# A change to a kernel

A Trainium2 kernel in Tile for eight cores. Each change is traced through the code before it is run; then its result is given, and at the end why.

## The inputs

From the reference program:

~~~python
kernel_name = 'mk_macaron_d1_jaxref_r8_591c04'
~~~

The reference program's inputs, by name, type and shape, before any split over the cores:

~~~text
L0_attn_x: bfloat16 [4, 512, 128]
L0_attn_Wa: bfloat16 [128, 16]
L0_attn_ba: bfloat16 [16]
L0_attn_We: bfloat16 [128, 16]
L0_attn_be: bfloat16 [16]
L0_attn_Wi: bfloat16 [128, 128]
L0_attn_Wo: bfloat16 [128, 128]
L0_attn_Wv: bfloat16 [128, 128]
L0_attn_Wout: bfloat16 [128, 128]
L0_attn_chi: bfloat16 [16]
L0_attn_beta_p: bfloat16 [16]
L0_attn_iv_p: bfloat16 [16]
L0_attn_ov_p: bfloat16 [16]
L0_ffn_gate_w: bfloat16 [128, 8]
L0_ffn_Wg: bfloat16 [8, 128, 256]
L0_ffn_Wu: bfloat16 [8, 128, 256]
L0_ffn_Wd: bfloat16 [8, 256, 128]
~~~

## The kernel

This version passes the check below. Lines that stand in the diff are not repeated here, as marked.

~~~python
import numpy as np
import concourse.bass as bass
import concourse.tile as tile
from concourse import mybir
from concourse.libnrt import (
    PhysicalAddress,
    get_dma_mask_from_physical,
    logical_to_physical_core_id,
    TRN2_NUM_CORES_PER_NODE as NODE,
)
BF = mybir.dt.bfloat16
F16 = mybir.dt.float16
F32 = mybir.dt.float32
# ... lines 14 to 32 stand in the diff
    for j in p:
        c16[j, 2, j ^ 4] = -1.0 if j % 8 < 4 else 1.0
    return c32, c16
def kernel(tc, ins, outs):
# ... lines 37 to 56 stand in the diff
    c16_d = nc.inline_tensor(c16_np, name="c16")
    with (
# ... lines 59 to 87 stand in the diff
        wv = cp.tile([128, 160], BF, name="wv")
        nc.sync.dma_start(out=wv[:, 0:128], in_=ins["L0_attn_Wv"][:, :])
        nc.sync.dma_start(out=wv[:, 128:144], in_=ins["L0_attn_We"][:, :])
        nc.sync.dma_start(out=wv[:, 144:160], in_=ins["L0_attn_Wa"][:, :])
# ... lines 92 to 98 stand in the diff
        for i, nm in enumerate(["L0_attn_beta_p", "L0_attn_iv_p", "L0_attn_ov_p", "L0_attn_chi"]):
            src = ins[nm][:].unsqueeze(1).unsqueeze(2).to_broadcast([16, 8, 1])
            nc.sync.dma_start(out=prm[:, i : i + 1], in_=src)
        id32 = c32[:, 0:128]
# ... lines 103 to 172 stand in the diff
                    T.matmul(lg[:, 8 * t : 8 * t + 8], lhsT=x32[:, t * 128 : (t + 1) * 128], rhs=gw[:],
                             start=True, stop=True)
                mx = wp.tile([128, 2], F32, name="mx" + nm)
                lgv = lg[:, 0:16].rearrange("p (t e) -> p t e", e=8)
                V.tensor_reduce(out=mx[:], in_=lgv, op=ALU.max, axis=AX, negate=True)
# ... lines 178 to 270 stand in the diff
                pv = ps[:, 0 : 2 * n].rearrange("p (t n) -> p t n", n=n)
                for t in range(2):
                    T.matmul(pv[:, t], lhsT=src[:, t * 128 : (t + 1) * 128], rhs=wv[:, 0:n], start=True, stop=False)
                    T.matmul(pv[:, t], lhsT=onesrow[:], rhs=brow[:, 0:n], start=False, stop=True)
                ez = wp.tile([128, 2, n - 128], F32, name=f"ez{i}")
                S.activation(out=ez[:], in_=pv[:, :, 128:n], func=AF.Exp, scale=-1.0)
# ... lines 277 to 343 stand in the diff
~~~

## The check

Each version is built for the chip and then run in the instruction-level simulator with its race detector on. The run must end, and the outputs must be finite and agree with the reference within bounds. A version can fail by a data race, a semaphore race, a deadlock, NaN or inf, wrong values, a read of memory that it has not written, or a refusal by the build. The simulator fills memory that was never written with NaN and refuses most reads of bytes that still belong to an earlier tile. Tile gives a tile its slot at its first write; tiles of one tag take their slots in the order in which the code first writes them, while other ready work may be reordered; a deadlock over slots is found when the kernel is built.

## Change 1, to the kernel above

~~~diff
--- before.py
+++ after.py
@@ -14,19 +14,18 @@
 ALU = mybir.AluOpType
 AF = mybir.ActivationFunctionType
 AX = mybir.AxisListType.X
-N_ROUNDS = 6
+N_ROUNDS = 5
 FAN = 17
 def input_shard_spec():
     return {"L0_attn_x": (("core_a", "core_b"), "hbm", None)}
 def _consts():
-    c32 = np.zeros((128, 128 + 8 + 8 + 8), np.float32)
+    p = np.arange(128)
+    c32 = np.zeros((128, 128 + 8 + 8 * N_ROUNDS), np.float32)
     c32[:, :128] = np.eye(128)
-    p = np.arange(128)
     for r in range(N_ROUNDS):
-        c32[:, 128 + r] = (p % 16 + 1) * float(FAN) ** -(r + 1)
-    for e in range(8):
-        c32[e * 16, 136 + e] = 1.0
-    c32[:, 144] = -0.5
+        step = float(FAN) ** -(r + 1)
+        c32[:, 128 + r] = -(p % 16 + 1) * step
+        c32[p, 136 + 8 * r + p // 16] = step
     c16 = np.zeros((128, 3, 128), np.float16)
     c16[:, 0] = np.eye(128)
     c16[:, 1] = (p[:, None] // 16 == p[None, :] // 16)
@@ -37,20 +36,20 @@
     nc = tc.nc
     out = outs[0]
     V, S, T, G = nc.vector, nc.scalar, nc.tensor, nc.gpsimd
-    def peer_send(cc, dst, src, sem, xor=1):
+    ET = mybir.EngineType
+    def route(arm, rank):
+        node = arm.logical - arm.logical % 8
+        pd = logical_to_physical_core_id((node + rank) % NODE, arm.node_id_4, trn_type="TRN2")
+        pa = PhysicalAddress.from_phys(pd, node_id=arm.node_id_4)
+        return pa, get_dma_mask_from_physical(arm.pa.phys, pd)
+    def peer_send(cc, dst, src, sem):
         n = None
-        for arm in tc.SwitchCoreId([mybir.EngineType.Pool], n=4 * NODE):
-            me = arm.logical % 8
-            peer = (arm.logical - me + (me ^ xor)) % NODE
-            pd = logical_to_physical_core_id(peer, arm.node_id_4, trn_type="TRN2")
-            pa = PhysicalAddress.from_phys(pd, node_id=arm.node_id_4)
-            mask = get_dma_mask_from_physical(arm.pa.phys, pd)
+        for arm in tc.SwitchCoreId([ET.Pool], n=4 * NODE):
+            pa, mask = route(arm, arm.logical % 8 ^ 1)
             k = bin(mask).count("1")
             assert n in (None, k)
             n = k
-            cc.remote_dma(
-                dst, src, remote_sem=sem, pid=pa.pnc, routing_id=pa.rid, dma_engine_mask=mask
-            )
+            cc.remote_dma(dst, src, remote_sem=sem, pid=pa.pnc, routing_id=pa.rid, dma_engine_mask=mask)
         cc.wait_inc(sem, n, acquire=[dst])
     c32_np, c16_np = _consts()
     c32_d = nc.inline_tensor(c32_np, name="c32")
@@ -59,29 +58,31 @@
         tc.sbuf_pool(name="const", bufs=1) as cp,
         tc.sbuf_pool(name="work", bufs=1) as wp,
         tc.sbuf_pool(name="rot", bufs=3) as rp,
-        tc.psum_pool(name="psA", bufs=3) as pA,
+        tc.psum_pool(name="psA", bufs=2) as pA,
+        tc.psum_pool(name="psB", bufs=1) as pB,
         tc.psum_pool(name="psM", bufs=2) as pM,
     ):
+        wrm = cp.tile([128, 512], BF, name="wrm")
+        V.memset(wrm[:], 0.0)
+        S.preload_act_table_set("natural_log_exp_and_others")
         xb = cp.tile([128, 2, 128], BF, name="xb")
-        nc.sync.dma_start(out=xb[:], in_=ins["L0_attn_x"][0].rearrange("(c p) d -> p c d", p=128))
-        c32 = cp.tile([128, 152], F32, name="c32s")
-        nc.sync.dma_start(out=c32[:], in_=c32_d[:, :])
-        c16 = cp.tile([128, 3, 128], F16, name="c16s")
-        nc.sync.dma_start(out=c16[:], in_=c16_d[:, :, :])
+        nc.sync.dma_start(out=xb[:], in_=ins["L0_attn_x"][0].rearrange("(p c) d -> p c d", c=2))
+        c32 = cp.tile([128, 136 + 8 * N_ROUNDS], F32, name="c32s")
+        nc.scalar.dma_start(out=c32[:], in_=c32_d[:, :])
         gwb = cp.tile([128, 8], BF, name="gwb")
-        nc.scalar.dma_start(out=gwb[:], in_=ins["L0_ffn_gate_w"][:, :])
+        nc.sync.dma_start(out=gwb[:], in_=ins["L0_ffn_gate_w"][:, :])
         wg = cp.tile([128, 8, 256], BF, name="wg")
         wu = cp.tile([128, 8, 256], BF, name="wu")
         wd = cp.tile([128, 8, 2, 128], BF, name="wd")
-        for q in range(2):
+        c16 = cp.tile([128, 3, 128], F16, name="c16s")
+        def load_experts(q):
             es = slice(4 * q, 4 * q + 4)
-            nc.scalar.dma_start(out=wg[:, es], in_=ins["L0_ffn_Wg"][es].rearrange("e d i -> d e i"))
+            nc.sync.dma_start(out=wg[:, es], in_=ins["L0_ffn_Wg"][es].rearrange("e d i -> d e i"))
             nc.sync.dma_start(out=wu[:, es], in_=ins["L0_ffn_Wu"][es].rearrange("e d i -> d e i"))
-        for q in range(2):
-            es = slice(4 * q, 4 * q + 4)
-            nc.scalar.dma_start(
-                out=wd[:, es], in_=ins["L0_ffn_Wd"][es].rearrange("e (p h) d -> p e h d", h=2)
-            )
+            nc.sync.dma_start(out=wd[:, es], in_=ins["L0_ffn_Wd"][es].rearrange("e (p h) d -> p e h d", h=2))
+        load_experts(0)
+        nc.sync.dma_start(out=c16[:], in_=c16_d[:, :, :])
+        load_experts(1)
         wqk = cp.tile([128, 2, 128], BF, name="wqk")
         nc.sync.dma_start(out=wqk[:, 0], in_=ins["L0_attn_Wi"][:, :])
         nc.sync.dma_start(out=wqk[:, 1], in_=ins["L0_attn_Wo"][:, :])
@@ -92,7 +93,7 @@
         wo = cp.tile([128, 128], BF, name="wo")
         nc.sync.dma_start(out=wo[:], in_=ins["L0_attn_Wout"][:, :])
         brow = cp.tile([1, 160], BF, name="brow")
-        V.memset(brow[:], 0.0)
+        G.memset(brow[:], 0.0)
         nc.sync.dma_start(out=brow[:, 128:144], in_=ins["L0_attn_be"][:].unsqueeze(0))
         nc.sync.dma_start(out=brow[:, 144:160], in_=ins["L0_attn_ba"][:].unsqueeze(0))
         prm = cp.tile([128, 4], BF, name="prm")
@@ -103,70 +104,51 @@
         id16 = c16[:, 0]
         blk = c16[:, 1]
         gw = cp.tile([128, 8], F32, name="gw")
-        V.tensor_copy(gw[:], gwb[:])
-        ones32 = cp.tile([128, 128], F32, name="ones32")
-        G.memset(ones32[:], 1.0)
         onesrow = cp.tile([1, 128], BF, name="onesrow")
         G.memset(onesrow[:], 1.0)
-        mhalf = c32[:, 144:145].to_broadcast([128, 2])
+        eps = cp.tile([128, 1], F32, name="eps")
+        G.memset(eps[:], 1e-5)
         wqkz = cp.tile([128, 2, 16, 32], BF, name="wqkz")
         G.memset(wqkz[:], 0.0)
-        G.tensor_copy(wqkz[:, :, :, 0:8], wqk[:].rearrange("p a (h i) -> p a h i", i=8))
-        sg = cp.tile([128, 4], F32, name="sgp")
-        S.activation(out=sg[:, 0:3], in_=prm[:, 0:3], func=AF.Exp, scale=-1.0)
-        S.activation(out=sg[:, 3:4], in_=prm[:, 3:4], func=AF.Tanh)
-        V.tensor_scalar(out=sg[:, 0:3], in0=sg[:, 0:3], scalar1=1.0, scalar2=None, op0=ALU.add)
-        V.reciprocal(sg[:, 0:3], sg[:, 0:3])
-        gain = cp.tile([128, 1], F32, name="gain")
-        V.tensor_mul(gain[:], sg[:, 1:2], sg[:, 2:3])
-        V.tensor_mul(gain[:], gain[:], sg[:, 3:4])
-        ang = cp.tile([128, 2], F32, name="ang")
-        V.tensor_scalar(out=ang[:, 0:1], in0=sg[:, 0:1], scalar1=-float(np.pi), scalar2=float(np.pi / 2),
-                        op0=ALU.mult, op1=ALU.add)
-        V.tensor_scalar(out=ang[:, 1:2], in0=sg[:, 0:1], scalar1=float(np.pi), scalar2=None, op0=ALU.mult)
-        cs = cp.tile([128, 2], F32, name="cs")
-        S.activation(out=cs[:], in_=ang[:], func=AF.Sin)
-        V.tensor_scalar(out=cs[:], in0=cs[:], scalar1=gain[:], scalar2=None, op0=ALU.mult)
-        rot = cp.tile([128, 128], F16, name="rotm")
-        V.tensor_scalar(out=rot[:], in0=c16[:, 2], scalar1=cs[:, 1:2], scalar2=None, op0=ALU.mult)
-        V.scalar_tensor_tensor(out=rot[:], in0=id16, scalar=cs[:, 0:1], in1=rot[:], op0=ALU.mult, op1=ALU.add)
-        wop = pM.tile([128, 512], F32, name="m", tag="m")
-        T.matmul(wop[:, 0:128], lhsT=rot[:], rhs=wo[:], start=True, stop=True)
-        woutp = cp.tile([128, 128], F16, name="woutp")
-        V.tensor_copy(woutp[:], wop[:, 0:128])
+        va = [wp.tile([128, 2, 16, 10], F16, name=f"va{i}") for i in range(2)]
+        for i in range(2):
+            G.memset(va[i][:, :, :, 9:10], 1.0)
         affo = [wp.tile([128, 2, 8], F32, name=f"affo{i}") for i in range(2)]
         xTo = wp.tile([128, 256], F16, name="xTo")
         gath = wp.tile([128, 8, 256], BF, name="gath")
-        xr = wp.tile([128, 2, 128], F32, name="x0")
-        V.tensor_copy(xr[:], xb[:])
+        V.memzero(gath[:])
         with tc.collective(
             replica_groups=[list(range(8))],
             shared_outs=[affo[0][:], affo[1][:], xTo[:], gath[:]],
             sems=4,
-        ) as cc:
+        ) as cc, tc.manual_schedule(engines={ET.PE, ET.Activation, ET.DVE, ET.Pool}):
+            wps = pM.tile([128, 512], F32, name="m", tag="m")
+            for _ in range(12):
+                T.matmul(wps[:], lhsT=wrm[:, 0:128], rhs=wrm[:], start=True, stop=True)
             def layernorm_T(x, nm, want32):
                 st = wp.tile([128, 2, 6], F32, name="st" + nm)
                 mv = wp.tile([128, 2, 2], F32, name="mv" + nm)
                 rs = wp.tile([128, 2], F32, name="rs" + nm)
                 for t in range(2):
                     V.bn_stats(st[:, t], x[:, t])
+                for t in range(2):
                     V.bn_aggr(mv[:, t], st[:, t])
-                V.tensor_scalar(out=rs[:], in0=mv[:, :, 1], scalar1=1e-5, scalar2=None, op0=ALU.add)
-                G.tensor_tensor(out=rs[:], in0=rs[:], in1=mhalf, op=ALU.pow)
+                S.activation(out=rs[:], in_=mv[:, :, 1], func=AF.Ln, bias=eps[:])
+                S.activation(out=rs[:], in_=rs[:], func=AF.Exp, scale=-0.5)
                 xn = wp.tile([128, 2, 128], F32, name="xn" + nm)
                 ps = pM.tile([128, 512], F32, name="m", tag="m")
                 for t in range(2):
                     V.tensor_scalar(out=xn[:, t], in0=x[:, t], scalar1=mv[:, t, 0:1], scalar2=rs[:, t : t + 1],
                                     op0=ALU.subtract, op1=ALU.mult)
                     T.transpose(ps[:, t * 128 : (t + 1) * 128], xn[:, t], id32)
-                x16 = wp.tile([128, 256], F16, name="x16" + nm)
-                V.tensor_copy(x16[:], ps[:, 0:256])
                 x32 = None
                 if want32:
                     x32 = wp.tile([128, 256], F32, name="x32" + nm)
                     S.copy(x32[:], ps[:, 0:256])
+                x16 = wp.tile([128, 256], F16, name="x16" + nm)
+                V.tensor_copy(x16[:], ps[:, 0:256])
                 return x16, x32
-            def ffn(x, nm, ao, sem):
+            def ffn(x, nm, ao, sem, after_silu):
                 x16, x32 = layernorm_T(x, nm, True)
                 lg = pM.tile([128, 512], F32, name="m", tag="m")
                 for t in range(2):
@@ -178,93 +160,169 @@
                 aff = wp.tile([128, 2, 8], F32, name="aff" + nm)
                 den = wp.tile([128, 2], F32, name="den" + nm)
                 for t in range(2):
-                    S.activation(out=aff[:, t], in_=lgv[:, t], func=AF.Exp, bias=mx[:, t : t + 1],
-                                 accum_out=den[:, t : t + 1])
+                    S.activation(out=aff[:, t], in_=lgv[:, t], func=AF.Exp, bias=mx[:, t : t + 1])
+                S.preload_act_table(AF.Silu)
+                V.tensor_reduce(out=den[:], in_=aff[:], op=ALU.add, axis=AX)
                 V.reciprocal(den[:], den[:])
                 V.tensor_tensor(out=aff[:], in0=aff[:], in1=den[:].unsqueeze(2).to_broadcast([128, 2, 8]), op=ALU.mult)
                 peer_send(cc, ao[:], aff[:], sem)
-                y = wp.tile([128, 2, 8, 128], F16, name="y" + nm)
-                yp = None
-                for e in range(8):
-                    gu = pA.tile([128, 2, 2, 256], F32, name="a", tag="a")
+                rep = wp.tile([128, 4, 8, 16], F32, name="rep" + nm)
+                V.tensor_copy(rep[:, 0:2], aff[:].unsqueeze(3).to_broadcast([128, 2, 8, 16]))
+                y = wp.tile([128, 2, 128, 8], F16, name="y" + nm)
+                gus, yps, hs = {}, {}, {}
+                def pe_gu(e):
+                    gus[e] = gu = pA.tile([128, 2, 2, 256], F32, name="a", tag="a")
                     for k, w in enumerate((wg, wu)):
                         for hf in range(2):
                             T.matmul(gu[:, k, hf], lhsT=w[:, e, hf::2], rhs=x16[:], start=True, stop=True)
+                def silu_h(e):
                     sl = rp.tile([128, 2, 256], F16, name="sl")
-                    S.activation(out=sl[:], in_=gu[:, 0], func=AF.Silu)
-                    h = rp.tile([128, 2, 256], F16, name="h")
-                    V.tensor_tensor(out=h[:], in0=sl[:], in1=gu[:, 1], op=ALU.mult)
+                    S.activation(out=sl[:], in_=gus[e][:, 0], func=AF.Silu)
+                    hs[e] = rp.tile([128, 2, 256], F16, name="h")
+                    V.tensor_tensor(out=hs[e][:], in0=sl[:], in1=gus[e][:, 1], op=ALU.mult)
+                def pe_y(e):
                     if e % 2 == 0:
-                        yp = pM.tile([128, 2, 2, 128], F32, name="m", tag="m")
+                        yps[e // 2] = pB.tile([128, 2, 2, 128], F32, name="yp", tag="y")
                     for t in range(2):
                         for hf in range(2):
-                            T.matmul(yp[:, t, e % 2], lhsT=h[:, hf, t * 128 : (t + 1) * 128], rhs=wd[:, e, hf],
+                            T.matmul(yps[e // 2][:, e % 2, t], lhsT=hs[e][:, hf, t * 128 : (t + 1) * 128], rhs=wd[:, e, hf],
                                      start=(hf == 0), stop=(hf == 1))
-                    if e % 2 == 1:
-                        S.copy(y[:, :, e - 1 : e + 1], yp[:])
-                rep = wp.tile([128, 4, 8, 16], F32, name="rep" + nm)
-                V.tensor_copy(rep[:, 0:2], aff[:].unsqueeze(3).to_broadcast([128, 2, 8, 16]))
-                V.tensor_copy(rep[:, 2:4], ao[:].unsqueeze(3).to_broadcast([128, 2, 8, 16]))
-                at = pM.tile([128, 512], F32, name="m", tag="m")
-                for t in range(4):
-                    T.transpose(at[:, t * 128 : (t + 1) * 128], rep[:, t].rearrange("p e j -> p (e j)"), id32)
-                affT = wp.tile([128, 512], F32, name="affT" + nm)
-                V.tensor_copy(affT[:], at[:])
-                lo = wp.tile([128, N_ROUNDS + 1], F32, name="lo" + nm)
-                thr = wp.tile([128, N_ROUNDS + 1], F32, name="thr" + nm)
-                bas = wp.tile([128, N_ROUNDS + 1], F32, name="bas" + nm)
+                def y_out(q):
+                    S.copy(y[:, :, :, 2 * q : 2 * q + 2].rearrange("p t d e -> p e t d"), yps[q][:])
+                lo = wp.tile([128, N_ROUNDS], F32, name="lo" + nm)
+                thr = wp.tile([128, N_ROUNDS], F32, name="thr" + nm)
+                bas = wp.tile([128, N_ROUNDS], F32, name="bas" + nm)
                 cnt = wp.tile([128, N_ROUNDS], F32, name="cnt" + nm)
-                ind = wp.tile([128, N_ROUNDS], F16, name="ind" + nm)
+                ind = wp.tile([128, N_ROUNDS], F32, name="ind" + nm)
+                ind16 = wp.tile([128, N_ROUNDS], F16, name="ind16" + nm)
                 junk = wp.tile([128, 512], BF, name="junk" + nm)
-                V.memset(lo[:, 0:1], 0.0)
-                jv = lambda r: c32[:, 128 + r : 129 + r]
-                for r in range(N_ROUNDS):
-                    step = float(FAN) ** -(r + 1)
-                    th = jv(0) if r == 0 else thr[:, r : r + 1]
-                    V.tensor_scalar(out=junk[:], in0=affT[:], scalar1=th, scalar2=0.0, op0=ALU.is_ge, op1=ALU.add,
-                                    accum_out=cnt[:, r : r + 1])
-                    V.tensor_scalar(out=ind[:, r : r + 1], in0=cnt[:, r : r + 1], scalar1=127.5, scalar2=None, op0=ALU.is_ge)
-                    jp = pM.tile([128, 512], F32, name="m", tag="m")
-                    T.matmul(jp[:, 0:1], lhsT=blk, rhs=ind[:, r : r + 1], start=True, stop=True)
-                    if r + 1 < N_ROUNDS:
-                        V.tensor_tensor(out=bas[:, r : r + 1], in0=lo[:, r : r + 1], in1=jv(r + 1), op=ALU.add)
+                G.memset(lo[:, 0:1], 0.0)
+                njv = lambda r: c32[:, 128 + r : 129 + r]
+                G.tensor_tensor(out=bas[:, 0:1], in0=lo[:, 0:1], in1=njv(1), op=ALU.add)
+                at = pB.tile([128, 512], F32, name="at", tag="at")
+                def rep_T(k):
+                    for t in (2 * k, 2 * k + 1):
+                        T.transpose(at[:, t * 128 : (t + 1) * 128], rep[:, t].rearrange("p e j -> p (e j)"), id32)
+                def count(r):
+                    th = njv(0) if r == 0 else thr[:, r : r + 1]
+                    S.activation(out=junk[:], in_=at[:], func=AF.Sign, bias=th, accum_out=cnt[:, r : r + 1])
+                tb = pM.tile([128, 512], F32, name="m", tag="m")
+                def update(r):
+                    last = r + 1 == N_ROUNDS
+                    if not last:
+                        V.tensor_scalar(out=ind16[:, r : r + 1], in0=cnt[:, r : r + 1], scalar1=-257.0, scalar2=None, op0=ALU.is_ge)
+                        jp = pM.tile([128, 512], F32, name="m", tag="m")
+                        T.matmul(jp[:, 0:1], lhsT=blk, rhs=ind16[:, r : r + 1], start=True, stop=True)
+                    V.tensor_scalar(out=ind[:, r : r + 1], in0=cnt[:, r : r + 1], scalar1=-257.0, scalar2=None, op0=ALU.is_ge)
+                    T.matmul(tb[:, 0:8], lhsT=ind[:, r : r + 1].to_broadcast([128, 128]),
+                             rhs=c32[:, 136 + 8 * r : 144 + 8 * r], start=(r == 0), stop=last)
+                    if not last:
+                        step = -(float(FAN) ** -(r + 1))
                         V.scalar_tensor_tensor(out=thr[:, r + 1 : r + 2], in0=jp[:, 0:1], scalar=step,
                                                in1=bas[:, r : r + 1], op0=ALU.mult, op1=ALU.add)
-                    V.scalar_tensor_tensor(out=lo[:, r + 1 : r + 2], in0=jp[:, 0:1], scalar=step,
-                                           in1=lo[:, r : r + 1], op0=ALU.mult, op1=ALU.add)
-                sel = wp.tile([128, 8], F32, name="sel" + nm)
-                V.tensor_scalar(out=sel[:], in0=c32[:, 136:144], scalar1=lo[:, N_ROUNDS : N_ROUNDS + 1], scalar2=None,
-                                op0=ALU.mult)
-                tb = pM.tile([128, 512], F32, name="m", tag="m")
-                T.matmul(tb[:, 0:8], lhsT=ones32[:], rhs=sel[:], start=True, stop=True)
+                        V.scalar_tensor_tensor(out=lo[:, r + 1 : r + 2], in0=jp[:, 0:1], scalar=step,
+                                               in1=lo[:, r : r + 1], op0=ALU.mult, op1=ALU.add)
+                        if r + 2 < N_ROUNDS:
+                            V.tensor_tensor(out=bas[:, r + 1 : r + 2], in0=lo[:, r + 1 : r + 2], in1=njv(r + 2), op=ALU.add)
+                pe_gu(0)
+                rep_T(0)
+                pe_gu(1)
+                silu_h(0)
+                V.tensor_copy(rep[:, 2:4], ao[:].unsqueeze(3).to_broadcast([128, 2, 8, 16]))
+                pe_y(0)
+                silu_h(1)
+                pe_gu(2)
+                rep_T(1)
+                count(0)
+                silu_h(2)
+                pe_y(1)
+                update(0)
+                pe_gu(3)
+                y_out(0)
+                count(1)
+                silu_h(3)
+                pe_y(2)
+                update(1)
+                pe_gu(4)
+                count(2)
+                silu_h(4)
+                pe_y(3)
+                update(2)
+                pe_gu(5)
+                y_out(1)
+                count(3)
+                silu_h(5)
+                pe_y(4)
+                update(3)
+                pe_gu(6)
+                count(4)
+                silu_h(6)
+                pe_y(5)
+                pe_gu(7)
+                y_out(2)
+                silu_h(7)
+                update(4)
+                after_silu()
                 w = wp.tile([128, 2, 8], F32, name="w" + nm)
                 V.tensor_tensor(out=w[:], in0=aff[:], in1=tb[:, 0:8].unsqueeze(1).to_broadcast([128, 2, 8]), op=ALU.is_ge)
-                V.tensor_tensor(out=w[:], in0=w[:], in1=aff[:], op=ALU.mult)
-                acc = pM.tile([128, 512], F32, name="m", tag="m")
-                for t in range(2):
+                w16 = wp.tile([128, 2, 8], F16, name="w16" + nm)
+                V.tensor_tensor(out=w16[:], in0=w[:], in1=aff[:], op=ALU.mult)
+                yw = wp.tile([128, 2, 128, 8], F16, name="yw" + nm)
+                for t in range(2):
+                    V.tensor_tensor(out=yw[:, t, :, 0:6], in0=y[:, t, :, 0:6],
+                                    in1=w16[:, t, 0:6].unsqueeze(1).to_broadcast([128, 128, 6]), op=ALU.mult)
+                pe_y(6)
+                pe_y(7)
+                acc = pM.tile([128, 2, 128], F32, name="m", tag="m")
+                for t in range(2):
+                    V.tensor_tensor(out=yw[:, t, :, 6:8].rearrange("p d e -> p e d"), in0=yps[3][:, :, t],
+                                    in1=w16[:, t, 6:8].unsqueeze(2).to_broadcast([128, 2, 128]), op=ALU.mult)
                     for e in range(8):
-                        dg = rp.tile([128, 128], F16, name="dg", bufs=6)
-                        V.tensor_scalar(out=dg[:], in0=id16, scalar1=w[:, t, e : e + 1], scalar2=None, op0=ALU.mult)
-                        T.matmul(acc[:, t * 128 : (t + 1) * 128], lhsT=dg[:], rhs=y[:, t, e], start=(e == 0), stop=(e == 7))
+                        T.matmul(acc[:, t], lhsT=id16, rhs=yw[:, t, :, e], start=(e == 0), stop=(e == 7))
                 return acc
-            acc = ffn(xr, "f1", affo[0], cc.sems[0])
+            def fold_wout():
+                sg = cp.tile([128, 4], F32, name="sgp")
+                S.activation(out=sg[:, 0:3], in_=prm[:, 0:3], func=AF.Exp, scale=-1.0)
+                S.activation(out=sg[:, 3:4], in_=prm[:, 3:4], func=AF.Exp, scale=-2.0)
+                G.tensor_scalar(out=sg[:], in0=sg[:], scalar1=1.0, scalar2=None, op0=ALU.add)
+                V.reciprocal(sg[:], sg[:])
+                gain = cp.tile([128, 1], F32, name="gain")
+                ang = cp.tile([128, 2], F32, name="ang")
+                G.tensor_scalar(out=ang[:, 0:1], in0=sg[:, 0:1], scalar1=-float(np.pi), scalar2=float(np.pi / 2),
+                                op0=ALU.mult, op1=ALU.add)
+                G.tensor_scalar(out=ang[:, 1:2], in0=sg[:, 0:1], scalar1=float(np.pi), scalar2=None, op0=ALU.mult)
+                G.tensor_scalar(out=sg[:, 3:4], in0=sg[:, 3:4], scalar1=2.0, scalar2=-1.0, op0=ALU.mult, op1=ALU.add)
+                G.tensor_mul(gain[:], sg[:, 1:2], sg[:, 2:3])
+                G.tensor_mul(gain[:], gain[:], sg[:, 3:4])
+                cs = cp.tile([128, 2], F32, name="cs")
+                S.activation(out=cs[:], in_=ang[:], func=AF.Sin)
+                S.preload_act_table_set("natural_log_exp_and_others")
+                G.tensor_scalar(out=cs[:], in0=cs[:], scalar1=gain[:], scalar2=None, op0=ALU.mult)
+                rot = cp.tile([128, 2, 128], F16, name="rotm")
+                G.tensor_scalar(out=rot[:, 0], in0=c16[:, 2], scalar1=cs[:, 1:2], scalar2=None, op0=ALU.mult)
+                G.tensor_scalar(out=rot[:, 1], in0=id16, scalar1=cs[:, 0:1], scalar2=None, op0=ALU.mult)
+                return rot
+            xr = wp.tile([128, 2, 128], F32, name="x0")
+            V.tensor_copy(xr[:], xb[:])
+            V.tensor_copy(gw[:], gwb[:])
+            G.tensor_copy(wqkz[:, :, :, 0:8], wqk[:].rearrange("p a (h i) -> p a h i", i=8))
+            rots = []
+            acc = ffn(xr, "f1", affo[0], cc.sems[0], lambda: rots.append(fold_wout()))
             x1 = wp.tile([128, 2, 128], F32, name="x1")
-            V.scalar_tensor_tensor(out=x1[:].rearrange("p t d -> p (t d)"), in0=acc[:, 0:256], scalar=0.5,
-                                   in1=xr[:].rearrange("p t d -> p (t d)"), op0=ALU.mult, op1=ALU.add)
+            for t in range(2):
+                V.scalar_tensor_tensor(out=x1[:, t], in0=acc[:, t], scalar=0.5, in1=xr[:, t], op0=ALU.mult, op1=ALU.add)
             xT, _ = layernorm_T(x1, "at", False)
             peer_send(cc, xTo[:], xT[:], cc.sems[1])
             qT = wp.tile([128, 4, 256], F16, name="qT")
             kT = [wp.tile([128, 4, 256], F16, name=f"kT{i}") for i in range(2)]
-            va = [wp.tile([128, 2, 16, 10], F16, name=f"va{i}") for i in range(2)]
             apr = wp.tile([128, 2, 16], F32, name="apr")
-            for i in range(2):
-                G.memset(va[i][:, :, :, 9:10], 1.0)
-            def project(dst, which, src, eng):
+            def project(dst, which, src, cpy):
                 ps = pA.tile([128, 4, 256], F32, name="a", tag="a")
                 for g in range(4):
                     T.matmul(ps[:, g], lhsT=wqkz[:, which, 4 * g : 4 * g + 4].rearrange("p h i -> p (h i)"), rhs=src,
                              start=True, stop=True)
-                eng(dst[:], ps[:])
+                for g in (0, 2):
+                    cpy(dst[:, g : g + 2], ps[:, g : g + 2])
             def values(i, src):
                 n = 160 if i == 0 else 144
                 ps = pM.tile([128, 512], F32, name="m", tag="m")
@@ -277,67 +335,97 @@
                 V.tensor_scalar(out=ez[:], in0=ez[:], scalar1=1.0, scalar2=None, op0=ALU.add)
                 ex = wp.tile([128, 2, 16], F32, name=f"ex{i}")
                 V.reciprocal(ex[:], ez[:, :, 0:16])
-                if i == 0:
-                    V.tensor_scalar(out=apr[:], in0=ez[:, :, 16:32], scalar1=1e-8, scalar2=None, op0=ALU.mult)
                 for t in range(2):
                     V.tensor_tensor(out=va[i][:, t, :, 0:8],
                                     in0=pv[:, t, 0:128].rearrange("p (h d) -> p h d", d=8),
                                     in1=ex[:, t].unsqueeze(2).to_broadcast([128, 16, 8]), op=ALU.mult)
                 G.tensor_copy(va[i][:, :, :, 8], ex[:])
+                if i == 0:
+                    G.tensor_scalar(out=apr[:], in0=ez[:, :, 16:32], scalar1=1e-8, scalar2=None, op0=ALU.mult)
             project(qT, 0, xT[:], V.tensor_copy)
             project(kT[0], 1, xT[:], S.copy)
+            av = pB.tile([128, 2, 16, 16], F32, name="av", tag="y")
+            units = [(i, pr) for i in range(2) for pr in range(8)]
+            sps = {}
+            def scores(u):
+                i, pr = units[u]
+                sps[u] = sp = pA.tile([128, 2, 2, 256], F32, name="a", tag="a")
+                for kt in range(2):
+                    for z in range(2):
+                        hd = 2 * pr + z
+                        g, r = hd // 4, hd % 4
+                        rows = slice(32 * r, 32 * r + 32)
+                        T.matmul(sp[:, z, kt], lhsT=kT[i][rows, g, kt * 128 : (kt + 1) * 128], rhs=qT[rows, g],
+                                 start=True, stop=True, tile_position=(32 * r, 0))
+            def attend(u):
+                i, pr = units[u]
+                pe = rp.tile([128, 2, 2, 256], BF, name="pe")
+                S.activation(out=pe[:], in_=sps[u][:], func=AF.Exp, scale=float(1.0 / np.sqrt(8.0)))
+                return pe
+            def weigh(u, pe):
+                i, pr = units[u]
+                for z in range(2):
+                    hd = 2 * pr + z
+                    for kt in range(2):
+                        for qt in range(2):
+                            T.matmul(av[:, qt, hd, 0:10], lhsT=pe[:, z, kt, qt * 128 : (qt + 1) * 128],
+                                     rhs=va[i][:, kt, hd], start=(u == 0 and z == kt == qt == 0), stop=True,
+                                     skip_group_check=True)
+            scores(0)
             values(0, xT)
-            av = pM.tile([128, 2, 16, 16], F32, name="m", tag="m")
-            first = True
-            for i in range(2):
-                if i == 1:
+            scores(1)
+            pend = None
+            for u in range(16):
+                pe = attend(u)
+                if u == 1:
                     project(kT[1], 1, xTo[:], V.tensor_copy)
                     values(1, xTo)
-                for pr in range(8):
-                    sp = pA.tile([128, 2, 2, 256], F32, name="a", tag="a")
-                    for kt in range(2):
-                        for z in range(2):
-                            hd = 2 * pr + z
-                            g, r = hd // 4, hd % 4
-                            rows = slice(32 * r, 32 * r + 32)
-                            T.matmul(sp[:, z, kt], lhsT=kT[i][rows, g, kt * 128 : (kt + 1) * 128], rhs=qT[rows, g],
-                                     start=True, stop=True, tile_position=(32 * r, 0))
-                    pe = rp.tile([128, 2, 2, 256], BF, name="pe")
-                    S.activation(out=pe[:], in_=sp[:], func=AF.Exp, scale=float(1.0 / np.sqrt(8.0)))
-                    for z in range(2):
-                        hd = 2 * pr + z
-                        for kt in range(2):
-                            for qt in range(2):
-                                T.matmul(av[:, qt, hd, 0:10], lhsT=pe[:, z, kt, qt * 128 : (qt + 1) * 128],
-                                         rhs=va[i][:, kt, hd], start=first, stop=True, skip_group_check=True)
-                                first = False
+                weigh(u, pe)
+                if u + 2 < 16:
+                    scores(u + 2)
+                if u == 4:
+                    rot = rots[0]
+                    V.tensor_tensor(out=rot[:, 0], in0=rot[:, 0], in1=rot[:, 1], op=ALU.add)
+                    wop = pM.tile([128, 512], F32, name="m", tag="m")
+                    T.matmul(wop[:, 0:128], lhsT=rot[:, 0], rhs=wo[:], start=True, stop=True)
+                    woutp = cp.tile([128, 128], F16, name="woutp")
+                    V.tensor_copy(woutp[:], wop[:, 0:128])
             dn = wp.tile([128, 2, 16], F32, name="dn")
             V.tensor_tensor(out=dn[:], in0=apr[:], in1=av[:, :, :, 9], op=ALU.mult)
             V.tensor_tensor(out=dn[:], in0=dn[:], in1=av[:, :, :, 8], op=ALU.add)
             V.reciprocal(dn[:], dn[:])
             o = wp.tile([128, 2, 16, 8], F16, name="o")
+            oTp = pM.tile([128, 256], F16, name="m2", tag="m")
+            oT = wp.tile([128, 256], F16, name="oT")
+            ao = pM.tile([128, 512], F32, name="m", tag="m")
+            x2 = wp.tile([128, 2, 128], F32, name="x2")
             for t in range(2):
                 V.tensor_tensor(out=o[:, t], in0=av[:, t, :, 0:8], in1=dn[:, t].unsqueeze(2).to_broadcast([128, 16, 8]),
                                 op=ALU.mult)
-            oTp = pM.tile([128, 256], F16, name="m2", tag="m")
-            for t in range(2):
                 T.transpose(oTp[:, t * 128 : (t + 1) * 128], o[:, t].rearrange("p h d -> p (h d)"), id16)
-            oT = wp.tile([128, 256], F16, name="oT")
             V.tensor_copy(oT[:], oTp[:])
-            ao = pM.tile([128, 512], F32, name="m", tag="m")
             for t in range(2):
                 T.matmul(ao[:, t * 128 : (t + 1) * 128], lhsT=oT[:, t * 128 : (t + 1) * 128], rhs=woutp[:], start=True, stop=True)
-            x2 = wp.tile([128, 2, 128], F32, name="x2")
-            V.tensor_tensor(out=x2[:].rearrange("p t d -> p (t d)"), in0=ao[:, 0:256],
-                            in1=x1[:].rearrange("p t d -> p (t d)"), op=ALU.add)
-            acc = ffn(x2, "f2", affo[1], cc.sems[2])
+                V.tensor_tensor(out=x2[:, t], in0=ao[:, t * 128 : (t + 1) * 128], in1=x1[:, t], op=ALU.add)
+            acc = ffn(x2, "f2", affo[1], cc.sems[2], lambda: None)
             xf = wp.tile([128, 256], BF, name="xf")
-            V.scalar_tensor_tensor(out=xf[:], in0=acc[:, 0:256], scalar=0.5,
-                                   in1=x2[:].rearrange("p t d -> p (t d)"), op0=ALU.mult, op1=ALU.add)
-            inc = cc.remote_dma_broadcast_einops(gath[:], xf[:], remote_sem=cc.sems[3], repeat="R p f -> S p R f")
-            cc.wait_inc(cc.sems[3], inc, acquire=[gath[:]])
+            for t in range(2):
+                V.scalar_tensor_tensor(out=xf[:, t * 128 : (t + 1) * 128], in0=acc[:, t], scalar=0.5, in1=x2[:, t],
+                                       op0=ALU.mult, op1=ALU.add)
+            n_eng = 8
+            for arm in tc.SwitchCoreId([ET.Pool], n=4 * NODE):
+                me = arm.logical % 8
+                if me == 0:
+                    G.tensor_copy(gath[:, 0], xf[:])
+                    cc.wait_inc(cc.sems[3], 7 * n_eng, acquire=[gath[:]])
+                else:
+                    pa, mask = route(arm, 0)
+                    eng = [i for i in range(16) if mask >> i & 1][:n_eng]
+                    assert len(eng) == n_eng
+                    cc.remote_dma(gath[:, me], xf[:], remote_sem=cc.sems[3], pid=pa.pnc, routing_id=pa.rid,
+                                  dma_engine_mask=sum(1 << i for i in eng))
         for q, eng in ((0, nc.sync), (1, nc.scalar)):
             eng.dma_start(
-                out=out[2 * q : 2 * q + 2].rearrange("b (h c p) d -> p (b h) c d", h=2, c=2),
-                in_=gath[:, 4 * q : 4 * q + 4].rearrange("p r (c d) -> p r c d", c=2),
+                out=out[2 * q : 2 * q + 2].rearrange("b (h p c) d -> p (b h) (c d)", h=2, c=2),
+                in_=gath[:, 4 * q : 4 * q + 4],
             )
~~~

### Trace

1. The hunks, in order.
 - N_ROUNDS goes from 6 to 5. `c32` gets negated steps and a per-round step matrix.
 - `route` is split out of `peer_send`.
 - psA goes from 3 to 2 buffers, and psB is new (tags "y" and "at").
 - x is laid out as "(p c)". Loads move queues.
 - `gath` is zeroed, and `va` and `eps` are set early.
 - A manual schedule covers PE, Activation, DVE and Pool, with warm-up matmuls.
 - The layernorm uses Ln and Exp.
 - The FFN is interleaved by hand. Counting uses Sign, `tb` accumulates in PSUM, and the combine uses `yw`.
 - `fold_wout` runs after the last silu of f1.
 - Attention is pipelined over 16 units.
 - The final broadcast becomes a gather onto rank 0, and the output view changes.

2. PSUM space. A psA tile [128,2,2,256] F32 is 4096 B, two banks, so two buffers take four. In psB, `yp`, `av` and `at` are 2048 B each, so the two tags take two banks. psM takes two. The total is eight, all that the Trainium skill's PSUM page gives a partition.

3. Constants. `c32` is 128+8+40 = 176 wide, and the tile is `136 + 8 * N_ROUNDS` = 176. Columns 128 to 132 hold the negated steps. The last matrix occupies 168 to 175. `p` is now defined before its uses, including the remaining `for j in p`.

4. Is the Sign count the old test? With g above, l below and z equal out of 512, the sum is g−l. Exactly 128 at or above without ties gives 128−384 = −256. 127 above plus one tie gives 127−384 = −257. 127 without a tie gives −258. `is_ge -257.0` separates these cases. Several ties raise the sum only where g plus part of z already allows it, which needs equal fp32 values at the threshold.

5. The search recurrence. `lo[0]` = 0 and `bas[0]` = `njv(1)`. Round 0 uses `njv(0)` as bias. `update(0)` writes thr[1] = −jp/17 + bas[0], lo[1], and bas[1] = lo[1]+njv(2). At r=2, bas[3] uses `njv(4)`. At r=3 thr[4] and lo[4] are written, and no bas since 5 < 5 is false. At r=4 `update` writes only `ind` and `tb`. No column is read before its write. `tb` sums step times indicator per expert, which is the positive threshold, on all 128 rows through the broadcast stationary operand. The resolution is 17^-5, about 7e-7. A wrong extra token needs an affinity that close below the cut, which is unlikely.

6. `tb` accumulates over five updates with start only at r=0. Could another start clear its bits? `jp` takes the other psM slot, and the clear covers only its own bank. No tile shares the bank of `tb`, so the sum survives.

7. Slots of "m" in `ffn`: the first writes run ps, lg, jp0, tb, jp1, jp2, jp3, acc. `tb` keeps one slot until `w` reads it. Each jp is released by the DVE writes of thr and lo in its own update, ahead of the next update. `acc` takes the slot of jp3. The last warm-up matmul releases `wps`, which nobody reads.

8. Slots of "y", one buffer. `pe_y(0)` and `pe_y(1)` fill yps[0], and `y_out(0)` precedes `pe_y(2)`. `y_out(1)` precedes `pe_y(4)`, and `y_out(2)` precedes `pe_y(6)`. yps[3] is read by DVE into `yw`. `av` is first written by `weigh(0)`, after that. No in-order engine stands before its own release.

9. Slots of "a". `pe_gu(2)` needs gu0, freed by `silu_h(0)`; `pe_gu(7)` needs gu5, freed by `silu_h(5)`. In attention, at u=1 sp2 is live, and `project(kT[1])` takes the place of sp1 after `attend(1)`. `scores(3)` needs the projection copied out or `attend(2)` done, and `attend(2)` needs `scores(2)` and stands on Activation behind the Exp of `values(1)`; the matmuls of both are earlier on PE. No cycle. `h` and `sl` have three buffers: h3 waits for `pe_y(0)`, h7 for `pe_y(4)`, both earlier.

10. Waiting on the peer. The DVE copy of `ao` into rep[:, 2:4] follows `silu_h(0)`. `rep_T(1)` and `count(0)` come after it. Each core sends before it waits in `peer_send`, and neither send depends on the peer's data of the same exchange, so the two cores do not block each other.

11. The combine. `y[:, :, :, 2q:2q+2]` viewed as p e t d matches yps [p, e, t, d]. `w16[:, t, 0:6].unsqueeze(1)` broadcasts to [128,128,6]. The 6:8 part has one PSUM input, within the limit of one per VectorE instruction. PE adds eight columns of `yw` through the identity. The group of t=0 ends before the start of t=1 clears bits; data stays. Bank reuse between DVE and PE is ordered by the tile tracking.

12. `fold_wout`: tanh(x) = 2/(1+exp(−2x))−1, as the scale and the final multiply-add give. rot[:, 0] and rot[:, 1] are added at u==4 on DVE before the `wop` matmul. GpSimd touches only SBUF here. For the layernorm, exp(−0.5·ln(var+eps)) equals the old power.

13. `weigh` starts only at u=0 with z, kt and qt zero, clearing the `av` bank; later columns overwrite first and then add, by the PSUM page's first idiom. The ones column of `va` is set before the collective. `values(1)` precedes `weigh(1)`, well before i=1 is needed at u=8.

14. Token order. Input row 2p+c goes to xb[p, c]. The output view "b (h p c) d" with `gath[:, 4q:4q+4]` puts rank 2b+h, partition p, column pair c at the same row. Attention and selection do not depend on the permutation.

15. The gather. Ranks 1 to 7 each send on exactly 8 engines, and `wait_inc(cc.sems[3], 7 * n_eng` expects 56. `peer_send` counts one increment per mask bit, so 56 needs every sender to finish. Rank 0 writes its own slice `gath[:, 0]`; the others hit disjoint slices. Could a remote write land before rank 0's `V.memzero(gath[:])`? `gath` is among `shared_outs`, and the collective's ready signals hold peers back; the memzero precedes the `with`.

16. What do ranks 1 to 7 write out? Their `gath` holds zeros, with no unwritten bytes, but not the result. Whether the check compares `out` on those ranks is not on the printed lines. The deliberate zeroing fits an output taken from rank 0, and a comparison on every rank would give wrong values. This stays open.

17. Weighing. No deadlock, illegal operand or unwritten read was found. The riskiest new access is the remote write into the zeroed `gath`, closed by `shared_outs` and the wait for 56. The leading residual risk is wrong values on ranks other than 0, then a mask with fewer than 8 engines, which the assert would refuse. The forecast is a pass.

Verdict before the run: it passes the check (chance of passing: 77 in 100).

### Result

The version passed the check.

## Why change 1 passed

A near version read memory that it had not written, or went out of bounds:

~~~text
concourse.bass_interp.WorkerFailure: Worker process crashed during simulation: 2 (exit code 1), 5 (exit code 1), 6 (exit code 1), 7 (exit code 1), 8 (exit code 1)
Worker 2 raised RuntimeError: Attempt to read data for sbuf tensor gath_164 (id: 28) accessed memory that's uninitialized
(The other workers' errors are in this exception's `raised`, and on stderr.)
~~~

From that version to this one:

~~~diff
--- before.py
+++ after.py
@@ -117,4 +117,5 @@
         xTo = wp.tile([128, 256], F16, name="xTo")
         gath = wp.tile([128, 8, 256], BF, name="gath")
+        V.memzero(gath[:])
         with tc.collective(
             replica_groups=[list(range(8))],
~~~

The easiest place to break is the closing store. After the change only core 0 collects the result: the other arms call `cc.remote_dma(gath[:, me], xf[:]`, which writes core 0's `gath`, and nothing in those arms writes their own. Yet the loop with `in_=gath[:, 4 * q : 4 * q + 4]` runs on all eight cores and reads the whole tile.

The line that keeps this right is `V.memzero(gath[:])`, which fills all 8 slices on every core before the collective opens. The near version differs only by lacking it. It stopped with `Attempt to read data for sbuf tensor gath_164 (id: 28) accessed memory that's uninitialized` on Worker 2, with 5 to 8 also crashed. The message names no instruction, but the closing store is the only line of the kernel that reads `gath`. The deciding rule, that a store's read of never-written SBUF memory is refused, comes from the stated check and the message.

On core 0 the store waits for the announced 56 increments (7 senders of 8), because `gath[:]` is in `acquire=`. The other arms announce nothing, and the join pads them up to the largest count, so their stores do not hang. They store zeros; the check accepted that. Before the change the broadcast filled `gath` on every core, so no zeroing was needed.

On a chip. No chip run of this version is shown, and a pass in the simulator leaves that open.

The trace in hindsight. Step 16 decided it: "no unwritten bytes" on ranks 1 to 7, because of the zeroing. Step 17 instead called the remote write the riskiest access. Step 4 is false in "Several ties raise the sum": with 128 at or above and z ties the sum is −256−z, so two ties give −258, which fails where the old test passed. Step 10 is false in "sends before it waits in `peer_send`": `cc.wait_inc` executes nothing there; the DVE read of `ao` waits. Step 15's ready signals rest on an unprinted mechanism. The result settles the doubt of step 16 (zeros on the other ranks passed) and that of step 17 (no mask of fewer than 8 engines stopped the build).

To carry over. When a broadcast to all cores becomes a gather onto one, check every later read of the buffer on the cores that no longer receive, and find the line that writes those bytes there.
